# Two-stage attention with interpolated gated residual and top-two expert feed-forward layer

A Trainium2 kernel in raw Bass, and a series of changes to it. Each change is traced through the code, then its result is given.

The kernel projects 16 tiles of `x` and 13 tiles of context into queries, keys and values in pairs of tiles, runs two attention phases ("a" and "b"), mixes the interpolated result of the first with the second through a gate, and routes each row to two experts. Each engine runs its own instruction stream, written with the helper `tiles`, which emits a `Fori` loop over pairs of tiles where there are enough of them. Many working tiles are double-buffered by the parity `p`, and eight PSUM banks carry scores, transposes and products. Named semaphores order the work: a producer attaches `then_inc` to an instruction, and a consumer waits for a count derived from the tile index. Many f32 matmuls are done through high and low f32r parts, while the rank counts multiply 0/1 matrices.

## The inputs

The reference program's inputs, by name, type and shape:

~~~text
x: float32 [1, 2048, 256]
ctx_1024: float32 [1, 1601, 256]
g_xattn: float32 [1]
g_ffn: float32 [1]
L0_xattn_Wq_c: float32 [256, 256]
L0_xattn_bq_c: float32 [256]
L0_xattn_Wk_s: float32 [256, 256]
L0_xattn_bk_s: float32 [256]
L0_xattn_Wv_s: float32 [256, 256]
L0_xattn_bv_s: float32 [256]
L0_xattn_Wq_s: float32 [256, 256]
L0_xattn_bq_s: float32 [256]
L0_xattn_Wk_c: float32 [256, 256]
L0_xattn_bk_c: float32 [256]
L0_xattn_Wv_c: float32 [256, 256]
L0_xattn_bv_c: float32 [256]
L0_xattn_Wg: float32 [256, 512]
L0_xattn_bg: float32 [256]
L0_ffn_Wg: float32 [256, 8]
L0_ffn_W1: float32 [8, 256, 1024]
L0_ffn_b1: float32 [8, 1024]
L0_ffn_W2: float32 [8, 1024, 256]
L0_ffn_b2: float32 [8, 256]
~~~

## The kernel

This version passes the check below. Parts that the changes do not touch are left out, as marked.

~~~python
import concourse.bass as bass
from concourse import mybir
from contextlib import ExitStack
P = 128
D = 256
DC = D // P
E = 8
HID = 1024
HC = HID // P
CAP = 512
CT = CAP // P
L = 2048
LT = L // P
C = 1601
CTX = -(-C // P)
CREM = C - (CTX - 1) * P
XPAIRS, CPAIRS = LT // 2, -(-CTX // 2)
CKEYS = C + 1
BANK = 512
ROW = D + 3
SKIP = 1 << 20
SCALE = 1.0 / 16
STEP = L // P
LN_EPS = 1e-5
class Tile:
    def __init__(self, i, half, p):
        self.i, self.half, self.p = i, half, p
    def ahead(self, d):
        p = (self.p + d) % 2
        return Tile(self.i + d, self.half + (self.p + d - p) // 2, p)
    def back(self, d):
        p = (self.p - d) % 2
        return Tile(self.i - d, self.half - (d + p - self.p) // 2, p)
def tiles(eng, first, last, body):
    i = first
    if i % 2:
        body(Tile(i, i // 2, 1))
        i += 1
    pairs = (last - i) // 2
    if pairs >= 2:
        with eng.Fori(i // 2, i // 2 + pairs) as half:
            body(Tile(half * 2, half, 0))
            body(Tile(half * 2 + 1, half, 1))
        i += 2 * pairs
    while i < last:
        body(Tile(i, i // 2, i % 2))
        i += 1
# ... lines 48 to 51 left out
def program(nc, x, ctx_in, g_xattn, g_ffn, Wq_c, bq_c, Wk_s, bk_s, Wv_s, bv_s, Wq_s, bq_s, Wk_c, bk_c,
# ... lines 53 to 55 left out
    ALU, ACT, AX = mybir.AluOpType, mybir.ActivationFunctionType, mybir.AxisListType
    stack = ExitStack()
    with stack:
        top = [(nc.sbuf_base + 63) // 64 * 64]
        def size(shape):
# ... lines 61 to 63 left out
            return (n + 31) // 32 * 32
        def at(name, offset, shape, dt=f32):
            return nc.alloc_sbuf_tensor_at(name, shape, dt, offset=offset)
        def region(n):
# ... lines 68 to 70 left out
        def sb(name, shape, dt=f32):
            return at(name, region(size(shape)), shape, dt)
# ... lines 73 to 79 left out
        def sem(name):
            return stack.enter_context(nc.semaphore(name))
# ... lines 82 to 96 left out
        pt = [at(f"probsT_{s}", r_pt + n * LT * P * 4, [P, LT, P], f32r) for n, s in enumerate(("high", "low"))]
        wT = [at(f"wT_{n}", r_work + n * DC * 2 * D * 4, [P, DC, 2, D], f32r) for n in range(6)]
        o = r_work + 6 * DC * 2 * D * 4
        tT = [[at(f"tT_{s}{p}", o + (2 * p + n) * 2 * D * 4, [P, DC, 2 * P], f32r) for n, s in enumerate(("high", "low"))] for p in range(2)]
        assert o + 8 * D * 4 <= r_work + 2 * L * 4 + 2 * LT * P * 4
        r_xres = region(2 * D * 4)
        tin = [sb("tin0", [P, 2, D]), at("tin1", r_xres, [P, 2, D])]
        x_all = at("x_all", r_vsub, [P, LT, D], f32)
        w_raw = at("w_raw", r_ksub, [P, 6, DC, D], f32)
        wg_raw = at("wg_raw", r_ksub + 6 * DC * D * 4, [P, DC, 2 * D], f32)
        wgT = sb("wgT", [P, 2 * DC, 2, D], f32r)
        ident = sb("ident", [P, P])
        before, every = sb("before", [P, P], f32r), sb("every", [P, P], f32r)
        upper = at("upper", r_vchar + 2048, [P, P])
        ones = at("ones_raw", r_vchar + 1024 + 512, [P, P])
        one = sb("one", [P, 1])
        tent = sb("tent", [P, P])
        tdist = sb("tdist", [P, P])
        tabs = sb("tabs", [P, P])
        tidx = at("tidx", r_vchar, [P, P], i32)
        VECS = E * HC + 4 * DC
        vec_rows = at("vec_rows", r_qsub + 1024, [VECS, P])
        vec_cols = sb("vec_cols", [P, VECS])
        b1c = vec_cols[:, 0:E * HC].rearrange("p (e c) -> p e c", c=HC)
        bias_cols = vec_cols[:, E * HC:VECS].rearrange("p (n c) -> p n c", c=DC)
        bias_rows = sb("bias_rows", [P, 3, D])
        gains = sb("gains", [P, 2])
        tgains = sb("tgains", [P, 2])
# ... lines 125 to 153 left out
        zgate = in_qsub("zgate", [P, D])
        tgate = in_qsub("tgate", [P, D])
        diff = in_qsub("diff", [P, D])
        mixed = in_qsub("mixed", [P, D])
        subt = in_qsub("subt", [P, D])
        base = in_qsub("base", [P, D])
        x1 = [in_qsub(f"x1_{p}", [P, D]) for p in range(2)]
        row = [sb(f"row{p}", [P, ROW]) for p in range(2)]
        st1 = sb("st1", [P, 6])
        mv1 = sb("mv1", [P, 2])
        rs1 = sb("rs1", [P, 2])
        xn2T = sb("xn2T", [P, DC, P])
        lmax = sb("lmax", [P, 2])
        pe_ = sb("pe_", [P, E])
        psm = sb("psm", [P, 2])
        prob = sb("prob", [P, E])
        best = sb("best", [P, 8])
        besti = sb("besti", [P, 8], u32)
        bestf = sb("bestf", [P, 8])
        wsum = sb("wsum", [P, 2])
        oneh = sb("oneh", [P, 2, E], f32r)
        slot0 = sb("slot0", [P, E, CT])
        counts = sb("counts", [P, 2, E])
        rank = sb("rank", [P, 2, E])
        over = sb("over", [P, 2, E])
        slotf = sb("slotf", [P, 2])
        sloti = [sb(f"sloti{p}", [P, 2], u32) for p in range(2)]
        place = inside(r_kchar, r_ksub)
        w1_raw = [place(f"w1_raw{p}", [P, DC, HID]) for p in range(2)]
        w2_raw = [place(f"w2_raw{p}", [P, HC, D]) for p in range(2)]
        w1s = [place(f"w1_{h}", [P, DC, HID], f32r) for h in ("high", "low")]
        w2s = place("w2s", [P, HC, 2, D], f32r)
        place = inside(r_ksub, r_qchar)
# ... lines 187 to 201 left out
        sub_rows = nc.dram_tensor("sub_rows", [CTX * P + 1, D], f32, kind="Internal").ap()
        routed = nc.dram_tensor("routed", [2 * E * CAP, ROW], f32, kind="Internal").ap()
        bank = [stack.enter_context(nc.psum_tensor(f"bank{b}", [P, BANK], f32)) for b in range(8)]
        scores, ptb, obank, misc = bank[0:4], bank[4:6], bank[6], bank[7]
        names = {}
        def s(name):
            if name not in names:
                names[name] = sem(name)
            return names[name]
        def then_wait(eng, ins, name, count):
            ins.then_inc(s(name), 1)
            eng.wait_ge(s(name), count)
        RANK_STEPS, CHOICE_STEPS, NORM_STEPS = 5, 6, 2
# ... lines 215 to 218 left out
        XFIRST = 4
        UNITS = 8
        VEC_LOADS, CONSTS = 5, 6
        def unit_bank(u):
            return bank[(u + 4) % 8]
        def unit_in(u):
            return unit_bank(u)[:].rearrange("p (c o) -> p c o", c=DC)
        def unit_out(u, part):
            return wT[u][:, :, part] if u < 6 else wgT[:, (u - 6) * DC:(u - 5) * DC, part]
        T_BANK, K_BANK, Q_BANK, V_BANK = ((bank[4 + n], bank[n]) for n in range(4))
        def pairs(eng, body):
            def pair(ph, u):
                return ph, u, 1 if ph == "c" and isinstance(u.i, int) and u.i == CPAIRS - 1 else 2
            def steps(ph, first, last):
                tiles(eng, first, last, lambda u: body(pair(ph, u), pair(ph, u.back(1))))
# ... lines 234 to 244 left out
        def wait_pair_of_two_before(eng, name, ph, u):
            if not (isinstance(u.i, int) and u.i < 2):
                eng.wait_ge(s(f"{ph}_{name}"), u.i - 1)
            elif ph == "c":
                eng.wait_ge(s(f"x_{name}"), XPAIRS - 1 + u.i)
        GROUPS_A = [range(4 * g, 4 * g + 4) for g in range(4)]
        GROUPS_B = [range(3 * g, 3 * g + 3) for g in range(3)] + [range(9, CTX)]
        CHUNKS_A = [(BANK * c, BANK) for c in range(4)]
        SLICE = CKEYS // 4 // 2 * 2
        CHUNKS_B = [(0, CKEYS - 3 * SLICE)] + [(CKEYS - (4 - c) * SLICE, SLICE) for c in (1, 2, 3)]
        AHEAD = HC - 2
        def ysum(c):
            return bank[c][:, 0:D]
        def row_bcast(v):
            return v.rearrange("(a n) -> a n", a=1).broadcast_to([P, v.shape[0]])
        @block.sync
        def _(sp):
# ... lines 262 to 266 left out
            for n, b in enumerate((bq_c, bk_c, bq_s, bk_s)):
                sp.dma_start(vec_rows[E * HC + n * DC:E * HC + (n + 1) * DC], b.rearrange("(c p) -> c p", p=P)).then_inc(s("vecs_in"), 16)
            sp.dma_start(vec_rows[0:E * HC], b1.rearrange("e (c p) -> (e c) p", p=P)).then_inc(s("vecs_in"), 16)
            sp.dma_start(x_all[:, XFIRST:LT], xv[:, XFIRST:LT]).then_inc(s("x_rest"), 16)
            for n, b in enumerate((bv_s, bv_c, bgate)):
                sp.dma_start(bias_rows[:, n], row_bcast(b)).then_inc(s("consts_in"), 16)
            for n, g in enumerate((g_xattn, g_ffn)):
                sp.dma_start(gains[:, n:n + 1], row_bcast(g)).then_inc(s("consts_in"), 16)
            sp.dma_start(wroute[:], Wroute.rearrange("(c p) e -> p c e", p=P)).then_inc(s("consts_in"), 16)
            sp.wait_ge(s("zrow"), 1)
            for e in range(2 * E):
                sp.dma_start(routed[e * CAP:(e + 1) * CAP].rearrange("(p r) n -> p r n", p=P), zrow[:]).then_inc(s("empty_in"), 16)
            def store_sub(t):
                sp.wait_ge(s("a_att"), t.i + 1)
                sp.dma_start(sub_rows[bass.ds(t.i * P + 1, P)], att[t.p][:]).then_inc(s(f"sub_out{t.p}"), 16)
            store_sub(Tile(0, 0, 0))
            sp.dma_start(sub_rows[0:1], att[0][0:1]).then_inc(s("sub_first"), 16)
            tiles(sp, 1, CTX - 1, store_sub)
            last = (CTX - 1) % 2
            sp.wait_ge(s("a_att"), CTX)
            sp.dma_start(sub_rows[(CTX - 1) * P + 1:C + 1], att[last][0:CREM]).then_inc(s("sub_edge"), 16)
            sp.dma_start(sub_rows[C + 1:C + 2], att[last][CREM - 1:CREM]).then_inc(s("sub_edge"), 16)
            sp.dma_start(sub_rows[C + 2:CTX * P + 1], att[last][CREM + 1:P]).then_inc(s("sub_edge"), 16)
            for name in ("sub_first", "sub_edge"):
                sp.wait_ge(s(name), 16 if name == "sub_first" else 48)
            sp.wait_ge(s("sub_out0"), 16 * ((CTX - 1) // 2))
            sp.wait_ge(s("sub_out1"), 16 * ((CTX - 1) // 2))
            def load_tile(t):
                wait(sp, s("base"), t.i - 1)
                sp.dma_start(xres[t.p][:], x[0, bass.ds(t.i * P, P)]).then_inc(s(f"xres_in{t.p}"), 16)
                wait(sp, s("interp"), t.i)
                sp.dma_start(subwin[:], sub_rows[bass.ds(t.i * (C // STEP), P)]).then_inc(s("subwin_in"), 16)
            load_tile(Tile(0, 0, 0))
            sp.wait_ge(s("a_pv"), CTX)
# ... lines 301 to 306 left out
            def load_bias(t):
                wait(sp, s("yb"), CT * (t.i - 1))
                sp.dma_start(b2r[:, t.p], b2[bass.ds(t.i, 1)].broadcast_to([P, D])).then_inc(s(f"b2_in{t.p}"), 16)
            def load_expert(t):
                sp.wait_ge(s("w1_split"), (t.i - 1) * HC)
                wait(sp, s("w2_split"), (t.i - 2) * HC)
                sp.dma_start(w1_raw[t.p][:], W1[bass.ds(t.i, 1)].rearrange("a (c p) h -> p (a c) h", p=P)).then_inc(s(f"w_in{t.p}"), 16)
                sp.dma_start(w2_raw[t.p][:], W2[bass.ds(t.i, 1)].rearrange("a (c p) d -> p (a c) d", p=P)).then_inc(s(f"w_in{t.p}"), 16)
                load_bias(t)
            sp.wait_ge(s("b_pv"), LT)
            load_bias(Tile(0, 0, 0))
            load_bias(Tile(1, 0, 1))
            sp.wait_ge(s("xg_in0"), 16 * CT)
            tiles(sp, 2, 3, load_expert)
            tiles(sp, 3, E, load_expert)
            for p in range(2):
                sp.wait_ge(s(f"y_out{p}"), 16 * CT * E // 2)
        @block.gpsimd
        def _(gp):
            def apart(name, count):
                gp.wait_ge(s(name), count)
                gp.sem_inc(s("g_passed"), 1)
            gp.memset(ident[:], 0.0)
            gp.memset(zrow[:], 0.0)
            gp.memset(one[:], 1.0)
            gp.memset(ones[:], 1.0).then_inc(s("g_fill"), 1)
            gp.wait_ge(s("g_fill"), 1)
            gp.affine_select(out=ident[:], in_=ident[:], compare_op=ALU.not_equal, fill=1.0, base=0,
                             pattern=[[-1, P]], channel_multiplier=1)
            gp.affine_select(out=upper[:], in_=ones[:], compare_op=ALU.is_gt, fill=0.0, base=0,
                             pattern=[[1, P]], channel_multiplier=-1).then_inc(s("ident"), 1)
            gp.memset(mhalf[:], -0.5)
            gp.iota(ztok[:], pattern=[[1, CT]], base=L, channel_multiplier=CT)
            gp.iota(tidx[:], pattern=[[2 * C, P]], base=C + L, channel_multiplier=-2 * L)
            gp.iota(ie[:, 0:E], pattern=[[1, E]], base=0, channel_multiplier=0)
            gp.iota(ie[:, E:2 * E], pattern=[[CAP, E]], base=0, channel_multiplier=0)
            gp.iota(slot_i[:], pattern=[[CAP, E], [P, CT]], base=0, channel_multiplier=1)
            gp.iota(tok_i[:], pattern=[[0, 1]], base=0, channel_multiplier=1).then_inc(s("g_iota"), 1)
            gp.wait_ge(s("g_iota"), 1)
            gp.tensor_copy(zrow[:, :, ROW - 1], ztok[:]).then_inc(s("zrow"), 1)
            for v in (0, 1):
                gp.tensor_scalar(base_e[:, v], ie[:, E:2 * E], float(v * E * CAP), None, ALU.add)
                gp.tensor_scalar(full_e[:, v], ie[:, E:2 * E], float(v * E * CAP + CAP), None, ALU.add)
                gp.tensor_scalar(counts[:, v], ie[:, E:2 * E], float(v * E * CAP), None, ALU.add)
            gp.tensor_copy(iota_e[:], ie[:, 0:E])
            gp.tensor_copy(slot0[:], slot_i[:])
            gp.tensor_copy(every[:], ones[:])
            gp.wait_ge(s("ident"), 1)
            gp.tensor_copy(before[:], upper[:])
            gp.tensor_copy(token[:], tok_i[:])
            gp.tensor_scalar(tdist[:], tidx[:], 1.0 / (2 * L), None, ALU.mult).then_inc(s("g_consts"), 1)
            def deviations(u):
                gp.wait_ge(s("vpe"), u.i + 1)
                gp.tensor_tensor(rstd[:, u.p], vpe[:, u.p], mhalf[:, 0:2], ALU.pow).then_inc(s("rstd"), 1)
            tiles(gp, 0, XPAIRS, deviations)
            def split_queries(src, t, ph):
                q = src[:, bass.ds(t.i, 1)].rearrange("p a c l -> p (a c) l")
                if not (isinstance(t.i, int) and t.i < 2):
                    apart(f"{ph}_scores", 4 * (t.i - 1))
                gp.tensor_copy(qs[t.p][0][:], q).then_inc(s(f"{ph}_qh"), 1)
                apart(f"{ph}_qh", t.i + 1)
                gp.tensor_tensor(qs[t.p][1][:], q, qs[t.p][0][:].bitcast(f32), ALU.subtract).then_inc(s(f"{ph}_q"), 1)
            gp.wait_ge(s("c_high_kqv"), 1)
            gp.wait_ge(s("x_high_kqv"), XPAIRS)
            split_queries(qsub, Tile(0, 0, 0), "a")
            split_queries(qsub, Tile(1, 0, 1), "a")
            gp.wait_ge(s("c_high_kqv"), CPAIRS)
            tiles(gp, 2, CTX, lambda t: split_queries(qsub, t, "a"))
            def residual_parts(j):
# ... lines 376 to 380 left out
                gp.wait_ge(s(f"xres_in{j.p}"), 16 * (j.half + 1))
                gp.tensor_tensor(base[:], subt[:], xres[j.p][:], ALU.add).then_inc(s("base"), 1)
            def inverse_deviation(j):
                gp.wait_ge(s("vpe1"), j.i + 1)
                gp.tensor_tensor(rs1[:, 1:2], rs1[:, 0:1], mhalf[:, 0:1], ALU.pow).then_inc(s("rs1"), 1)
            def route(j):
                apart("slots", j.i + 1)
                for v in range(2):
                    gp.indirect_dma_start(out=routed, out_offset=bass.IndirectOffsetOnAxis(ap=sloti[j.p][:, v:v + 1], axis=0),
                                          in_=row[j.p][:], in_offset=None,
                                          bounds_check=2 * E * CAP - 1, oob_is_err=False).then_inc(s(f"routed_out{j.p}"), 16)
            def b_step(t, cur=True, old=True, older=True, weights=False):
                if cur:
                    split_queries(qchar, t.ahead(1), "b")
                if old:
                    residual_parts(t.back(2))
                if weights:
                    split_first_weights(t.i - 4)
                if old:
                    inverse_deviation(t.back(2))
                if older:
                    route(t.back(3))
# ... lines 403 to 457 left out
            expert(Tile(E - 2, E // 2 - 1, 0))
            expert(Tile(E - 1, E // 2 - 1, 1), last=True)
            add_rows(Tile(E - 1, E // 2 - 1, 1))
        @block.scalar
        def _(act):
            act.dma_start(x_all[:, 0:XFIRST], xv[:, 0:XFIRST]).then_inc(s("x_first"), 16)
            def weights_high(u):
                act.wait_ge(s("wt_T"), u + 1)
                act.activation(unit_out(u, 0), unit_in(u), ACT.Copy).then_inc(s("wt_high"), 1)
            for u in range(4):
                weights_high(u)
            act.wait_ge(s("g_consts"), 1)
            def load_context(u, last=False):
                if last:
                    act.dma_start(tin[u.p][0:CREM, 0], ctx_in[0, C - CREM:C]).then_inc(s(f"tin_in{u.p}"), 16)
                else:
                    act.dma_start(tin[u.p][:], ctx_in[0, bass.ds(u.i * 2 * P, 2 * P)].rearrange("(a p) d -> p a d", p=P)).then_inc(s(f"tin_in{u.p}"), 16)
            def proj_step(cur, old):
                if cur:
                    ph, u, n = cur
                    act.wait_ge(s(f"{ph}_T"), u.i + 1)
                    if isinstance(u.i, int):
                        after = u.i + 2 if ph == "c" else u.i + 2 - XPAIRS
                        if 0 <= after < CPAIRS:
                            load_context(Tile(after, after // 2, u.p), after == CPAIRS - 1)
                    elif ph == "c":
                        load_context(u.ahead(2))
                    act.activation(tT[u.p][0][:, :, 0:n * P], T_BANK[u.p][:].rearrange("p (c l) -> p c l", c=DC)[:, :, 0:n * P],
                                   ACT.Copy).then_inc(s(f"{ph}_tT_high"), 1)
                    if not old:
                        for u in range(4, UNITS):
                            weights_high(u)
                if old:
                    ph, j, n = old
                    kd, vd, qd, bn = (kchar, vchar, qchar, 0) if ph == "x" else (ksub, vsub, qsub, 2)
                    if ph == "x" and isinstance(j.i, int) and j.i == 0:
                        act.wait_ge(s("vec_T"), 1)
                        act.activation(vec_cols[:], V_BANK[1][:, 0:VECS], ACT.Copy).then_inc(s("vec_cols"), 1)
                        act.wait_ge(s("vec_cols"), 1)
                    act.wait_ge(s(f"{ph}_mm"), j.i + 1)
                    if ph == "c" and isinstance(j.i, int) and j.i == 0:
                        act.wait_ge(s("empty_in"), 16 * 2 * E)
                    for oc in range(DC):
                        cols = slice(oc * 2 * P, oc * 2 * P + n * P)
                        m = act.activation(kd[0][:, oc, bass.ds(j.i * 2 * P, n * P)], K_BANK[j.p][:, cols], ACT.Identity,
                                           bias=bias_cols[:, bn + 1, oc:oc + 1])
                    m.then_inc(s(f"{ph}_high_k"), 1)
                    for oc in range(DC):
                        cols = slice(oc * 2 * P, oc * 2 * P + n * P)
                        act.activation(qd[:, bass.ds(j.i * 2, n), oc], Q_BANK[j.p][:, cols].rearrange("p (a l) -> p a l", a=n), ACT.Identity,
                                       bias=bias_cols[:, bn, oc:oc + 1])
                    act.activation(vd[:, bass.ds(j.i * 2, n), 0:D], V_BANK[j.p][:, 0:n * D].rearrange("p (a d) -> p a d", a=n),
                                   ACT.Copy).then_inc(s(f"{ph}_high_kqv"), 1)
            pairs(act, proj_step)
            act.wait_ge(s("consts_in"), CONSTS * 16)
            act.activation(tgains[:], gains[:], ACT.Tanh).then_inc(s("tgains"), 1)
            def high(t, g, ph, groups):
                n = len(groups[g])
                act.wait_ge(s(f"{ph}_T{g % 2}"), 2 * t.i + g // 2 + 1)
                act.activation(pt[0][:, groups[g][0]:groups[g][0] + n], ptb[g % 2][:, 0:n * P].rearrange("p (k l) -> p k l", k=n),
                               ACT.Copy).then_inc(s(f"{ph}_high{g % 2}"), 1)
            def exps(t, c, ph, chunks, keys):
                act.wait_ge(s(f"{ph}_bias"), t.i + 1)
                o, w = chunks[c][0], min(chunks[c][1], keys - chunks[c][0])
                act.activation(probs[t.p][:, o:o + w], scores[c][:, 0:w], ACT.Exp, bias=nbias[:, t.p:t.p + 1], scale=SCALE,
                               accum_out=esum[:, t.p, c:c + 1]).then_inc(s(f"{ph}_exp"), 1)
            def a_step(t, cur=True, prev=True):
                b = t.back(1)
                for g in range(2):
# ... lines 527 to 534 left out
                    exps(t, 2, "a", CHUNKS_A, L)
                    exps(t, 3, "a", CHUNKS_A, L)
            a_step(Tile(0, 0, 0), prev=False)
            tiles(act, 1, CTX, a_step)
            def tent_weights(j):
                if isinstance(j.i, int) and j.i == 0:
                    act.wait_ge(s("g_consts"), 1)
                else:
                    act.wait_ge(s("interp"), j.i)
                    act.wait_ge(s("tdist"), j.i)
                act.activation(tabs[:], tdist[:], ACT.Abs).then_inc(s("tabs"), 1)
                act.wait_ge(s("tabs"), j.i + 1)
                act.activation(tent[:], tabs[:], ACT.Relu, scale=-1.0, bias=one[:]).then_inc(s("tent"), 1)
            def rows_transposed(o):
                act.wait_ge(s("xn2_T"), o.i + 1)
                act.activation(xn2T[:], obank[:, 0:D].rearrange("p (c l) -> p c l", c=DC), ACT.Copy).then_inc(s("xn2T"), 1)
            def interpolated(j):
                act.wait_ge(s("interp"), j.i + 1)
                if not (isinstance(j.i, int) and j.i < 1):
                    act.wait_ge(s("base"), j.i)
                act.activation(sub[:], misc[:, 0:D], ACT.Copy)
                act.activation(subt[:], misc[:, 0:D], ACT.Copy, scale=tgains[:, 0:1]).then_inc(s("sub"), 1)
            def logit_exps(o):
                act.wait_ge(s("lmax"), o.i + 1)
                act.activation(pe_[:], obank[:, 0:E], ACT.Exp, bias=lmax[:, 0:1], accum_out=psm[:, 0:1]).then_inc(s("lexp"), 1)
            def gate_high(j):
                act.wait_ge(s("gate_T"), j.i + 1)
                act.activation(ginT[0][:], misc[:].rearrange("p (c l) -> p c l", c=2 * DC), ACT.Copy).then_inc(s("gin_high"), 1)
            def gate_tanh(j):
                act.wait_ge(s("z"), j.i + 1)
                act.activation(tgate[:], zgate[:], ACT.Tanh, scale=0.5).then_inc(s("tgate"), 1)
            def b_step(t, cur=True, prev=True, old=True, older=True):
                b, j, o = t.back(1), t.back(2), t.back(3)
                if old:
                    interpolated(j)
                if older:
                    rows_transposed(o)
                if old:
                    gate_high(j)
                if older:
                    logit_exps(o)
                if prev:
                    high(b, 0, "b", GROUPS_B)
                    high(b, 1, "b", GROUPS_B)
                    high(b, 2, "b", GROUPS_B)
                if cur:
                    exps(t, 0, "b", CHUNKS_B, C)
                if old:
                    gate_tanh(j)
                if prev:
                    high(b, 3, "b", GROUPS_B)
                if cur:
                    exps(t, 1, "b", CHUNKS_B, C)
                    exps(t, 2, "b", CHUNKS_B, C)
                    exps(t, 3, "b", CHUNKS_B, C)
                if old:
                    act.wait_ge(s("x1"), j.i + 1)
                    act.dma_start(ov[bass.ds(j.i * P, P)], x1[j.p][:]).then_inc(s(f"x1_out{j.p}"), 16)
                if prev:
                    tent_weights(b)
# ... lines 595 to 606 left out
            def rows_high(t):
                for dc in range(DC):
                    act.wait_ge(s("xg_T"), DC * t.i + dc + 1)
                    act.activation(xgT[t.p][0][:, dc], bank[4 + dc][:], ACT.Copy).then_inc(s("xgT_high"), 1)
            def weighted(t, c):
                act.wait_ge(s("yb"), CT * t.i + c + 1)
                if c == 0 and not (isinstance(t.i, int) and t.i == 0):
                    b = t.back(1)
                    act.wait_ge(s(f"y_out{b.p}"), 16 * CT * (b.half + 1))
                act.activation(yo[:, c], yb[:, c], ACT.Copy, scale=wt[:, t.p, c:c + 1]).then_inc(s("yo"), 1)
            def gelu(t, hc):
                act.wait_ge(s("h_mm"), HC * t.i + hc + 1)
                if not (isinstance(t.i, int) and t.i == 0 and hc < 2):
                    act.wait_ge(s("hid_low"), HC * t.i + hc - 1)
                act.activation(hid[hc % 2][:], bank[6 + hc % 2][:], ACT.Gelu_apprx_tanh,
                               bias=b1c[:, bass.ds(t.i, 1), hc].rearrange("p a -> p a")).then_inc(s("gelu"), 1)
            def w1_high(t, hc):
                if hc == 0:
# ... lines 625 to 656 left out
        def _(dve):
# ... lines 658 to 681 left out
            def proj_step(cur, old):
                if cur:
                    ph, u, n = cur
                    if ph == "x" and not (isinstance(u.i, int) and u.i in (0, XPAIRS - 1)):
                        norm(u.ahead(1))
                    dve.wait_ge(s(f"{ph}_tT_high"), u.i + 1)
                    dve.tensor_tensor(tT[u.p][1][:, :, 0:n * P], T_BANK[u.p][:].rearrange("p (c l) -> p c l", c=DC)[:, :, 0:n * P],
                                      tT[u.p][0][:, :, 0:n * P].bitcast(f32), ALU.subtract).then_inc(s(f"{ph}_tT_low"), 1)
                    if not old:
                        for w in range(4, UNITS):
                            weights_low(w)
                    if ph == "x" and isinstance(u.i, int) and u.i == 0:
                        dve.wait_ge(s("x_rest"), 16)
                    if ph == "x" and not (isinstance(u.i, int) and u.i >= XPAIRS - 2):
                        x_moments(u.ahead(2))
                if old:
                    ph, j, n = old
                    kd, vd, bn = (kchar, vchar, 0) if ph == "x" else (ksub, vsub, 2)
                    if ph == "x" and isinstance(j.i, int) and j.i == 0:
                        dve.wait_ge(s("vec_cols"), 1)
                    dve.wait_ge(s(f"{ph}_high_k"), j.i + 1)
                    for oc in range(DC):
                        at_ = bass.ds(j.i * 2 * P, n * P)
                        dve.scalar_tensor_tensor(kd[1][:, oc, at_], K_BANK[j.p][:, oc * 2 * P:oc * 2 * P + n * P], bias_cols[:, bn + 1, oc:oc + 1],
                                                 kd[0][:, oc, at_].bitcast(f32), ALU.add, ALU.subtract)
                    dve.wait_ge(s(f"{ph}_high_kqv"), j.i + 1)
                    dve.tensor_tensor(vd[:, bass.ds(j.i * 2, n), D:2 * D], V_BANK[j.p][:, 0:n * D].rearrange("p (a d) -> p a d", a=n),
                                      vd[:, bass.ds(j.i * 2, n), 0:D].bitcast(f32), ALU.subtract).then_inc(s(f"{ph}_low_v"), 1)
# ... lines 710 to 719 left out
            def row_maxima(t, ph):
                dve.wait_ge(s(f"{ph}_max"), 4 * t.i + 4)
                dve.tensor_reduce(nmx[:, t.p:t.p + 1], mx[:, t.p], AX.X, ALU.max, negate=True).then_inc(s(f"{ph}_nmx"), 1)
            def softmax_bias(t, ph):
                dve.wait_ge(s(f"{ph}_nmx"), t.i + 1)
                dve.tensor_scalar(nbias[:, t.p:t.p + 1], nmx[:, t.p:t.p + 1], SCALE, None, ALU.mult).then_inc(s(f"{ph}_bias"), 1)
            def low(t, g, ph, groups):
                n, k = len(groups[g]), groups[g][0]
# ... lines 728 to 730 left out
            def inverse_sums(t, ph):
                dve.wait_ge(s(f"{ph}_exp"), 4 * t.i + 4)
                then_wait(dve, dve.reduce_sum(zsum[:], esum[:, t.p], AX.X), f"{ph}_norm_chain", NORM_STEPS * t.i + 1)
                dve.reciprocal(rz[:, t.p:t.p + 1], zsum[:]).then_inc(s(f"{ph}_norm_chain"), 1)
            def attention_rows(t, ph, n):
# ... lines 736 to 742 left out
                dve.scalar_tensor_tensor(att[t.p][:], obank[:, 0:D], rz[:, t.p:t.p + 1], bias_rows[:, n],
                                         ALU.mult, ALU.add).then_inc(s(f"{ph}_att"), 1)
            def a_step(t, cur=True, prev=True, old=True):
                b = t.back(1)
                if old:
# ... lines 748 to 780 left out
            for p in range(2):
                dve.memset(probs[p][:, C:CTX * P], 0.0).then_inc(s("b_pad"), 1)
            attention_rows(last, "a", 1)
            def rank_rows(j):
                dve.wait_ge(s("rank_mm"), j.i + 1)
                wait(dve, s("counts"), j.i)
                dve.tensor_tensor(rank[:], misc[:, 0:2 * E].rearrange("p (v e) -> p v e", v=2), counts[:], ALU.add).then_inc(s("rank_chain"), 1)
                dve.tensor_tensor(counts[:], misc[:, 2 * E:4 * E].rearrange("p (v e) -> p v e", v=2), counts[:], ALU.add).then_inc(s("counts"), 1)
            def slots(j):
                dve.wait_ge(s("rank_chain"), RANK_STEPS * j.i + 1)
                then_wait(dve, dve.tensor_tensor(over[:], rank[:], full_e[:], ALU.is_ge), "rank_chain", RANK_STEPS * j.i + 2)
                then_wait(dve, dve.scalar_tensor_tensor(rank[:], over[:], float(SKIP), rank[:], ALU.mult, ALU.add), "rank_chain", RANK_STEPS * j.i + 3)
                then_wait(dve, dve.tensor_tensor(rank[:], rank[:], oneh[:].bitcast(f32), ALU.mult), "rank_chain", RANK_STEPS * j.i + 4)
                then_wait(dve, dve.reduce_sum(slotf[:], rank[:], AX.X), "rank_chain", RANK_STEPS * j.i + 5)
                dve.tensor_copy(sloti[j.p][:], slotf[:]).then_inc(s("slots"), 1)
            def gate_low(j):
                dve.wait_ge(s("gin_high"), j.i + 1)
                dve.tensor_tensor(ginT[1][:], misc[:].rearrange("p (c l) -> p c l", c=2 * DC), ginT[0][:].bitcast(f32), ALU.subtract).then_inc(s("gin_low"), 1)
            def gate_argument(j):
                dve.wait_ge(s("gate_mm"), j.i + 1)
                dve.tensor_tensor(zgate[:], misc[:, 0:D], bias_rows[:, 2], ALU.add).then_inc(s("z"), 1)
            def mix(j):
                dve.wait_ge(s("tgate"), j.i + 1)
                dve.wait_ge(s("diff"), j.i + 1)
                then_wait(dve, dve.scalar_tensor_tensor(mixed[:], tgate[:], 1.0, diff[:], ALU.add, ALU.mult), "mixed", j.i + 1)
                dve.wait_ge(s("base"), j.i + 1)
                if not (isinstance(j.i, int) and j.i < 2):
                    dve.wait_ge(s(f"x1_out{j.p}"), 16 * j.half)
                dve.scalar_tensor_tensor(x1[j.p][:], mixed[:], thalf[:], base[:], ALU.mult, ALU.add).then_inc(s("x1"), 1)
            def moments(j):
                dve.wait_ge(s("x1"), j.i + 1)
                then_wait(dve, dve.bn_stats(st1[:], x1[j.p][:]), "st1", j.i + 1)
                dve.sem_inc(s("v_passed"), 1)
                then_wait(dve, dve.bn_aggr(mv1[:], st1[:]), "mv1", j.i + 1)
                dve.tensor_scalar(rs1[:, 0:1], mv1[:, 1:2], LN_EPS, None, ALU.add).then_inc(s("vpe1"), 1)
            def norm_rows(j):
                dve.wait_ge(s("rs1"), j.i + 1)
                if not (isinstance(j.i, int) and j.i < 2):
                    dve.wait_ge(s(f"routed_out{j.p}"), 32 * j.half)
                dve.tensor_scalar(row[j.p][:, 0:D], x1[j.p][:], mv1[:, 0:1], rs1[:, 1:2], ALU.subtract, ALU.mult).then_inc(s("xn2"), 1)
            def logit_maxima(o):
                dve.wait_ge(s("logits"), o.i + 1)
                dve.tensor_reduce(lmax[:, 0:1], obank[:, 0:E], AX.X, ALU.max, negate=True).then_inc(s("lmax"), 1)
            def choose(o):
                n = CHOICE_STEPS * o.i
                dve.wait_ge(s("lexp"), o.i + 1)
                then_wait(dve, dve.reciprocal(psm[:, 1:2], psm[:, 0:1]), "choice_chain", n + 1)
                then_wait(dve, dve.tensor_scalar(prob[:], pe_[:], psm[:, 1:2], None, ALU.mult), "choice_chain", n + 2)
                dve.sem_inc(s("v_passed"), 1)
                then_wait(dve, dve.max(best[:], prob[:]), "choice_chain", n + 3)
                dve.sem_inc(s("v_passed"), 1)
                dve.max_index(besti[:], best[:], prob[:]).then_inc(s("besti"), 1)
                dve.tensor_scalar(wsum[:, 0:1], best[:, 0:1], best[:, 1:2], 1e-9, ALU.add, ALU.add).then_inc(s("choice_chain"), 1)
            def choice_weights(o):
# ... lines 835 to 844 left out
                for v in range(2):
                    dve.tensor_scalar(oneh[:, v], iota_e[:], bestf[:, v:v + 1], None, ALU.is_equal).then_inc(s("oneh"), 1)
            def b_step(t, cur=True, prev=True, old=True, older=True):
                b, j, o = t.back(1), t.back(2), t.back(3)
                if cur:
                    maxima(t, 0, "b", CHUNKS_B, C)
                if old:
                    dve.wait_ge(s("tabs"), j.i + 1)
                    dve.tensor_scalar(tdist[:], tdist[:], C / STEP - C // STEP, None, ALU.add).then_inc(s("tdist"), 1)
                if cur:
# ... lines 855 to 977 left out
        def _(pe):
# ... lines 979 to 992 left out
            def proj_step(cur, old):
                if cur:
                    ph, u, n = cur
                    if ph == "x" and isinstance(u.i, int) and u.i < 2:
                        pe.wait_ge(s("wt_low"), 4 * u.i + 1)
                    if ph == "x":
                        pe.wait_ge(s("tin_norm"), u.i + 1)
                    else:
                        pe.wait_ge(s(f"tin_in{u.p}"), 16 * (u.half + 1))
                    wait_pair_of_two_before(pe, "tT_low", ph, u)
                    for dc in range(DC):
                        for a in range(n):
                            m = pe.transpose(T_BANK[u.p][:, (dc * 2 + a) * P:(dc * 2 + a + 1) * P], tin[u.p][:, a, dc * P:(dc + 1) * P], ident[:])
                    m.then_inc(s(f"{ph}_T"), 1)
                    if not old:
                        for u in range(4, UNITS):
                            weight_transposes(u)
                if old:
                    ph, j, n = old
                    w0 = 0 if ph == "x" else 3
                    pe.wait_ge(s(f"{ph}_tT_low"), j.i + 1)
                    wait_pair_of_two_before(pe, "low_v", ph, j)
                    if ph == "x" and isinstance(j.i, int) and j.i == 0:
                        pe.wait_ge(s("wt_low"), 4)
                    if ph == "x" and j.p == 1:
                        pe.wait_ge(s("vec_cols"), 1)
                    for dst, w in ((K_BANK, wT[w0 + 1]), (Q_BANK, wT[w0])):
                        for oc in range(DC):
                            for dc in range(DC):
                                three(dst[j.p][:, oc * 2 * P:oc * 2 * P + n * P],
                                      [w[:, dc, h, oc * P:(oc + 1) * P] for h in range(2)],
                                      [tT[j.p][h][:, dc, 0:n * P] for h in range(2)], dc == 0, dc == DC - 1)
                    for a in range(n):
                        for dc in range(DC):
                            m = three(V_BANK[j.p][:, a * D:(a + 1) * D], [tT[j.p][h][:, dc, a * P:(a + 1) * P] for h in range(2)],
                                      [wT[w0 + 2][:, dc, h] for h in range(2)], dc == 0, dc == DC - 1)
                    m.then_inc(s(f"{ph}_mm"), 1)
                    if ph == "x" and isinstance(j.i, int) and j.i == 0:
                        pe.wait_ge(s("wt_low"), UNITS)
                        pe.wait_ge(s("vecs_in"), VEC_LOADS * 16)
                        pe.transpose(V_BANK[1][:, 0:VECS], vec_rows[:], ident[0:VECS, 0:VECS]).then_inc(s("vec_T"), 1)
# ... lines 1034 to 1061 left out
            def values(t, g, ph, v, groups):
# ... lines 1063 to 1070 left out
                if g == 3:
                    m.then_inc(s(f"{ph}_pv"), 1)
            def a_step(t, cur=True, prev=True):
                b = t.back(1)
                if cur:
# ... lines 1076 to 1117 left out
            def interpolate(j):
                pe.wait_ge(s("tent"), j.i + 1)
                pe.wait_ge(s("subwin_in"), 16 * (j.i + 1))
                if not (isinstance(j.i, int) and j.i < 2):
                    pe.wait_ge(s("counts"), j.i - 1)
                elif isinstance(j.i, int) and j.i == 1:
                    pe.wait_ge(s("z"), 1)
                pe.matmul(misc[:, 0:D], tent[:], subwin[:], start=True, stop=True).then_inc(s("interp"), 1)
            def gate_transposes(j):
                pe.wait_ge(s("b_att"), j.i + 1)
# ... lines 1128 to 1133 left out
                pe.wait_ge(s("gin_high"), j.i + 1)
                pe.wait_ge(s("gin_low"), j.i + 1)
                for k in range(2 * DC):
                    m = three(misc[:, 0:D], [ginT[h][:, k] for h in range(2)], [wgT[:, k, h] for h in range(2)], k == 0, k == 2 * DC - 1)
                m.then_inc(s("gate_mm"), 1)
            def rank_products(o):
                pe.wait_ge(s("oneh"), 2 * (o.i + 1))
                if isinstance(o.i, int) and o.i == LT - 1:
                    pe.wait_ge(s("counts"), LT - 1)
                else:
                    pe.wait_ge(s("z"), o.i + 2)
                pe.matmul(misc[:, 0:2 * E], before[:], oneh[:].rearrange("p v e -> p (v e)"), start=True, stop=True)
                pe.matmul(misc[:, 2 * E:4 * E], every[:], oneh[:].rearrange("p v e -> p (v e)"), start=True, stop=True).then_inc(s("rank_mm"), 1)
            def b_step(t, cur=True, prev=True, old=True, older=True):
                b, j, o = t.back(1), t.back(2), t.back(3)
                if cur:
                    score(t, 0, "b", ksub, CHUNKS_B)
                if old:
                    interpolate(j)
                if cur:
                    score(t, 1, "b", ksub, CHUNKS_B)
                if older:
                    norm_transposes(o)
                if old:
                    gate_transposes(j)
                if cur:
                    score(t, 2, "b", ksub, CHUNKS_B)
                if older:
                    logit_products(o)
                if prev:
                    transpose_probs(b, 0, "b", GROUPS_B)
                if cur:
                    score(t, 3, "b", ksub, CHUNKS_B)
                if old:
                    gate_products(j)
                if prev:
                    transpose_probs(b, 1, "b", GROUPS_B)
                    transpose_probs(b, 2, "b", GROUPS_B)
                    if older:
                        pe.wait_ge(s("lexp"), o.i + 1)
                    values(b, 0, "b", vsub, GROUPS_B)
                    transpose_probs(b, 3, "b", GROUPS_B)
                    values(b, 1, "b", vsub, GROUPS_B)
                    values(b, 2, "b", vsub, GROUPS_B)
                if older:
                    rank_products(o)
                if prev:
                    values(b, 3, "b", vsub, GROUPS_B)
# ... lines 1182 to 1236 left out
_INS = ['x', 'ctx_1024', 'g_xattn', 'g_ffn', 'L0_xattn_Wq_c', 'L0_xattn_bq_c', 'L0_xattn_Wk_s', 'L0_xattn_bk_s',
# ... lines 1238 to 1240 left out
def kernel(**inputs):
# ... lines 1242 to 1247 left out
    for name in _INS:
        a = _np.ascontiguousarray(inputs[name])
        arrays[f"in_{name}_dram"] = a
        args.append(nc.dram_tensor(f"in_{name}_dram", a.shape, _mybir.dt.from_np(a.dtype), kind="ExternalInput").ap())
    out = nc.dram_tensor("out_0_dram", (1, L, D), _mybir.dt.float32, kind="ExternalOutput").ap()
# ... lines 1253 to 1256 left out
~~~

## The check

Each version is built for the chip and then run in the instruction-level simulator with its race detector on. The run must end, and the outputs must be finite and agree with the reference within bounds. A version can fail by a data race (a PSUM bank conflict among them), a semaphore race, a deadlock, NaN or inf, wrong values, a read of memory that it has not written, or a refusal by the build. The simulator fills memory that was never written with NaN and refuses most reads of bytes that still belong to an earlier tile.

## Change 1, to the kernel above

~~~diff
--- before.py
+++ after.py
@@ -1,6 +1,6 @@
 import concourse.bass as bass
 from concourse import mybir
-from contextlib import ExitStack
+from contextlib import ExitStack, contextmanager
 P = 128
 D = 256
 DC = D // P
@@ -163,6 +163,7 @@
         mv1 = sb("mv1", [P, 2])
         rs1 = sb("rs1", [P, 2])
         xn2T = sb("xn2T", [P, DC, P])
+        lg = sb("lg", [P, E])
         lmax = sb("lmax", [P, 2])
         pe_ = sb("pe_", [P, E])
         psm = sb("psm", [P, 2])
@@ -276,6 +277,14 @@
             sp.wait_ge(s("zrow"), 1)
             for e in range(2 * E):
                 sp.dma_start(routed[e * CAP:(e + 1) * CAP].rearrange("(p r) n -> p r n", p=P), zrow[:]).then_inc(s("empty_in"), 16)
+            def load_context(u):
+                wait_pair_of_two_before(sp, "T", "c", u)
+                sp.dma_start(tin[u.p][:], ctx_in[0, bass.ds(u.i * 2 * P, 2 * P)].rearrange("(a p) d -> p a d", p=P)).then_inc(s(f"tin_in{u.p}"), 16)
+            tiles(sp, 0, 2, load_context)
+            tiles(sp, 2, CPAIRS - 1, load_context)
+            last = CPAIRS - 1
+            wait_pair_of_two_before(sp, "T", "c", Tile(last, last // 2, last % 2))
+            sp.dma_start(tin[last % 2][0:CREM, 0], ctx_in[0, C - CREM:C]).then_inc(s(f"tin_in{last % 2}"), 16)
             def store_sub(t):
                 sp.wait_ge(s("a_att"), t.i + 1)
                 sp.dma_start(sub_rows[bass.ds(t.i * P + 1, P)], att[t.p][:]).then_inc(s(f"sub_out{t.p}"), 16)
@@ -467,21 +476,10 @@
             for u in range(4):
                 weights_high(u)
             act.wait_ge(s("g_consts"), 1)
-            def load_context(u, last=False):
-                if last:
-                    act.dma_start(tin[u.p][0:CREM, 0], ctx_in[0, C - CREM:C]).then_inc(s(f"tin_in{u.p}"), 16)
-                else:
-                    act.dma_start(tin[u.p][:], ctx_in[0, bass.ds(u.i * 2 * P, 2 * P)].rearrange("(a p) d -> p a d", p=P)).then_inc(s(f"tin_in{u.p}"), 16)
             def proj_step(cur, old):
                 if cur:
                     ph, u, n = cur
                     act.wait_ge(s(f"{ph}_T"), u.i + 1)
-                    if isinstance(u.i, int):
-                        after = u.i + 2 if ph == "c" else u.i + 2 - XPAIRS
-                        if 0 <= after < CPAIRS:
-                            load_context(Tile(after, after // 2, u.p), after == CPAIRS - 1)
-                    elif ph == "c":
-                        load_context(u.ahead(2))
                     act.activation(tT[u.p][0][:, :, 0:n * P], T_BANK[u.p][:].rearrange("p (c l) -> p c l", c=DC)[:, :, 0:n * P],
                                    ACT.Copy).then_inc(s(f"{ph}_tT_high"), 1)
                     if not old:
@@ -790,7 +788,7 @@
                 dve.wait_ge(s("rank_chain"), RANK_STEPS * j.i + 1)
                 then_wait(dve, dve.tensor_tensor(over[:], rank[:], full_e[:], ALU.is_ge), "rank_chain", RANK_STEPS * j.i + 2)
                 then_wait(dve, dve.scalar_tensor_tensor(rank[:], over[:], float(SKIP), rank[:], ALU.mult, ALU.add), "rank_chain", RANK_STEPS * j.i + 3)
-                then_wait(dve, dve.tensor_tensor(rank[:], rank[:], oneh[:].bitcast(f32), ALU.mult), "rank_chain", RANK_STEPS * j.i + 4)
+                then_wait(dve, dve.tensor_tensor(rank[:], rank[:], oneh[:], ALU.mult), "rank_chain", RANK_STEPS * j.i + 4)
                 then_wait(dve, dve.reduce_sum(slotf[:], rank[:], AX.X), "rank_chain", RANK_STEPS * j.i + 5)
                 dve.tensor_copy(sloti[j.p][:], slotf[:]).then_inc(s("slots"), 1)
             def gate_low(j):
~~~

The change moves the context loads into `tin` from the scalar queue to the sync queue behind `wait_pair_of_two_before`, drops the `bitcast(f32)` of `oneh` in `slots`, and adds an unused tile `lg` and import. Two things are to be checked: whether each sync load overwrites `tin` only after the transposes reading that half have finished, and whether `tensor_tensor` reads the f32r `oneh` beside `rank` with unchanged values.

A load of context pair `u` overwrites `tin[u.p]`, last read by the transposes two pairs earlier. There are 8 x pairs and 7 context pairs. Pair 0 waits for `x_T` at 7, which covers x pair 6 in `tin[0]`; pair 1 waits for 8, which covers x pair 7. Later pairs wait for `c_T` at `u.i - 1`, which covers pair `u.i - 2`; the last, pair 6, waits for 5.

The increment sits on a pair's final transpose, and the Trainium skill's page "TensorE: Matmul & The Clock Gate" states that matmuls complete in program order. From pair 2 on, load `u` depends on transposes that need load `u - 2`, queued in front of it; loads 0 and 1 depend on x transposes, whose `x_rest` load is queued in front too, so no circle forms. Four loads bring `tin_in0` to the 64 that pair 6 awaits.

`oneh` is written by `ALU.is_equal`, so it holds 0 or 1, in four-byte elements. VectorE converts each stream element from its own dtype and computes in FP32. `rank` times 0 or 1 is therefore the same product as through the f32 view, and `slotf` is unchanged.

Verdict: it passes the check.

Result: the version passed the check.

## Change 2, on top of change 1

~~~diff
--- before.py
+++ after.py
@@ -106,10 +106,8 @@
         wg_raw = at("wg_raw", r_ksub + 6 * DC * D * 4, [P, DC, 2 * D], f32)
         wgT = sb("wgT", [P, 2 * DC, 2, D], f32r)
         ident = sb("ident", [P, P])
-        before, every = sb("before", [P, P], f32r), sb("every", [P, P], f32r)
-        upper = at("upper", r_vchar + 2048, [P, P])
-        ones = at("ones_raw", r_vchar + 1024 + 512, [P, P])
-        one = sb("one", [P, 1])
+        before = sb("before", [P, P])
+        ones = sb("ones", [P, P])
         tent = sb("tent", [P, P])
         tdist = sb("tdist", [P, P])
         tabs = sb("tabs", [P, P])
@@ -172,7 +170,7 @@
         besti = sb("besti", [P, 8], u32)
         bestf = sb("bestf", [P, 8])
         wsum = sb("wsum", [P, 2])
-        oneh = sb("oneh", [P, 2, E], f32r)
+        oneh = sb("oneh", [P, 2, E])
         slot0 = sb("slot0", [P, E, CT])
         counts = sb("counts", [P, 2, E])
         rank = sb("rank", [P, 2, E])
@@ -337,12 +335,11 @@
                 gp.sem_inc(s("g_passed"), 1)
             gp.memset(ident[:], 0.0)
             gp.memset(zrow[:], 0.0)
-            gp.memset(one[:], 1.0)
             gp.memset(ones[:], 1.0).then_inc(s("g_fill"), 1)
             gp.wait_ge(s("g_fill"), 1)
             gp.affine_select(out=ident[:], in_=ident[:], compare_op=ALU.not_equal, fill=1.0, base=0,
                              pattern=[[-1, P]], channel_multiplier=1)
-            gp.affine_select(out=upper[:], in_=ones[:], compare_op=ALU.is_gt, fill=0.0, base=0,
+            gp.affine_select(out=before[:], in_=ones[:], compare_op=ALU.is_gt, fill=0.0, base=0,
                              pattern=[[1, P]], channel_multiplier=-1).then_inc(s("ident"), 1)
             gp.memset(mhalf[:], -0.5)
             gp.iota(ztok[:], pattern=[[1, CT]], base=L, channel_multiplier=CT)
@@ -359,9 +356,6 @@
                 gp.tensor_scalar(counts[:, v], ie[:, E:2 * E], float(v * E * CAP), None, ALU.add)
             gp.tensor_copy(iota_e[:], ie[:, 0:E])
             gp.tensor_copy(slot0[:], slot_i[:])
-            gp.tensor_copy(every[:], ones[:])
-            gp.wait_ge(s("ident"), 1)
-            gp.tensor_copy(before[:], upper[:])
             gp.tensor_copy(token[:], tok_i[:])
             gp.tensor_scalar(tdist[:], tidx[:], 1.0 / (2 * L), None, ALU.mult).then_inc(s("g_consts"), 1)
             def deviations(u):
@@ -542,7 +536,7 @@
                     act.wait_ge(s("tdist"), j.i)
                 act.activation(tabs[:], tdist[:], ACT.Abs).then_inc(s("tabs"), 1)
                 act.wait_ge(s("tabs"), j.i + 1)
-                act.activation(tent[:], tabs[:], ACT.Relu, scale=-1.0, bias=one[:]).then_inc(s("tent"), 1)
+                act.activation(tent[:], tabs[:], ACT.Relu, scale=-1.0, bias=ones[:, 0:1]).then_inc(s("tent"), 1)
             def rows_transposed(o):
                 act.wait_ge(s("xn2_T"), o.i + 1)
                 act.activation(xn2T[:], obank[:, 0:D].rearrange("p (c l) -> p c l", c=DC), ACT.Copy).then_inc(s("xn2T"), 1)
@@ -1141,7 +1135,7 @@
                 else:
                     pe.wait_ge(s("z"), o.i + 2)
                 pe.matmul(misc[:, 0:2 * E], before[:], oneh[:].rearrange("p v e -> p (v e)"), start=True, stop=True)
-                pe.matmul(misc[:, 2 * E:4 * E], every[:], oneh[:].rearrange("p v e -> p (v e)"), start=True, stop=True).then_inc(s("rank_mm"), 1)
+                pe.matmul(misc[:, 2 * E:4 * E], ones[:], oneh[:].rearrange("p v e -> p (v e)"), start=True, stop=True).then_inc(s("rank_mm"), 1)
             def b_step(t, cur=True, prev=True, old=True, older=True):
                 b, j, o = t.back(1), t.back(2), t.back(3)
                 if cur:
~~~

The change makes `before` and `oneh` plain f32, gives `ones` its own memory in place of `every`, `upper` and `one`, and removes the gpsimd copies and their `ident` wait. Two things are to be checked: whether every read of `before` and `ones` is ordered after the gpsimd write, and whether both matmuls in `rank_products` get operands of matching dtype and leave exact counts in `misc`.

`gp.memset(ones[:], 1.0)` and the `affine_select` into `before` both precede the `tdist` instruction that raises `g_consts`. The Trainium skill's page "GPSIMD Engine Reference" states that a core starts an instruction after its share of the previous one, and that completion needs all eight cores. So `g_consts` covers both writes.

ScalarE waits for it before reading `ones[:, 0:1]`. TensorE reaches `rank_products(o)` after `interpolate` of that tile, which waits for `tent`, signalled by ScalarE behind `g_consts`. The next two remaining instructions after the removed `ident` wait read `tok_i` and `tidx`, behind `g_iota`. `ones` now has its own `sb` bytes rather than a place inside `r_vchar`.

`before`, `ones` and `oneh` are all f32, so both matmuls match. Their elements are 0 or 1 over 128 rows, so each sum is at most 128 and exact in FP32. The outputs fill columns 0 to 15 and 16 to 31 of `misc`; by the Trainium skill's page "PSUM — Partial Sum Buffer", the second start clears status bits, not data.

Verdict: it passes the check.

Result: the version passed the check.

## Change 3, on top of change 2

~~~diff
--- before.py
+++ after.py
@@ -471,6 +471,10 @@
                 weights_high(u)
             act.wait_ge(s("g_consts"), 1)
             def proj_step(cur, old):
+                if old and old[0] == "x" and isinstance(old[1].i, int) and old[1].i == 0:
+                    act.wait_ge(s("vec_T"), 1)
+                    act.activation(vec_cols[:], V_BANK[1][:, 0:VECS], ACT.Copy).then_inc(s("vec_cols"), 1)
+                    act.wait_ge(s("vec_cols"), 1)
                 if cur:
                     ph, u, n = cur
                     act.wait_ge(s(f"{ph}_T"), u.i + 1)
~~~

The change adds, at the top of the scalar `proj_step`, a copy of the block that waits for `vec_T` and fills `vec_cols`, and leaves the later block in place. Two things are to be checked: whether `vec_T` can arrive before that step's `tT_high` is signalled, and whether `V_BANK[1]` and `vec_cols` stay free of conflicting accesses until both copies finish, given the waits for `vec_cols` at 1.

The added block runs with pair 1 as `cur` and pair 0 as `old`, before `x_tT_high` reaches 2. TensorE raises `vec_T` behind `x_tT_low` at 1, `wt_low` at `UNITS` and `vecs_in`, and its transposes of pair 1 take no `tT_low` wait because `u.i < 2`. None of these asks for `x_tT_high` at 2, so the first place holds.

The first copy raises `vec_cols` to 1 and is awaited. The later block finds `vec_T` still at 1 and issues a second copy of all 72 columns, but `act.wait_ge(s("vec_cols"), 1)` already holds. `x_mm` is at 1 too, since TensorE signals it in front of `vec_T`. The key activation then reads `bias_cols[:, bn + 1, oc:oc + 1]`, column 66 of `vec_cols`, with nothing ordering it after the second write; consecutive ACTIVATEs overlap.

With `bank[3]` unchanged the copy rewrites equal bytes, so this overlap alone would not harm a chip. `V_BANK[1]` is also exposed: TensorE's pair 1 passes its wait at 1. That write comes later, behind `x_tT_low` at 2 and pair 1's key and query products. The bias read is a data race.

Verdict: it fails with a data race.

Result: the version failed with a data race.

~~~text
RaceCondition: Single-core race (core 0)
READ(vec_cols_85) without proper synchronization with prior op WRITE(vec_cols_85) which is Activation instruction #13, but this READ is only synchronized with Activation instructions through #11.
Prior Instruction I-1270 : ACT Activation wait:S[vec_T]>=1 out=[dt.float32@vec_cols_85_set:[[72, 128], [1, 72]]] in=[dt.float32@bank3_set:[[512, 128], [1, 72]], 0, 1, 0] func=ActivationFunctionType.Copy  update:S[vec_cols]++1
Current Instruction I-1273 : ACT Activation wait:S[x_mm]>=1 out=[dt.float32r@kchar_high_49_set:[[4096, 128], [1, 256]]] in=[dt.float32@bank5_set:[[512, 128], [1, 256]], dt.float32@vec_cols_85_set+66:[[72, 128], [1, 1]], 1, 0] func=ActivationFunctionType.Identity 
~~~
